# A change to a kernel

A Trainium2 kernel in raw Bass. Each change is traced through the code before it is run; then its result is given, and at the end why.

## The inputs

From the reference program:

~~~python
kernel_name = 'mk_adj_resnorm_d1_adj_r2_a086b0'
_drawn_inputs = setup_inputs
def setup_inputs(seed: int=0):
    np.random.seed(seed)
    _w = jnp.asarray
    def _rec_inputs():
        import jax
        import jax.numpy as jnp
        _gk = jax.random.key(seed)
        x = -0.0005963 + 1.001 * jax.random.normal(jax.random.fold_in(_gk, 1), (2048, 256), jnp.float32)
        _a = jax.random.bernoulli(jax.random.fold_in(_gk, 2), 0.00195312, (2048, 2048))
        _a = jnp.logical_or(_a, jnp.swapaxes(_a, -1, -2))
        _a = jnp.logical_or(_a, jnp.eye(2048, dtype=bool))
        _af = _a.astype(jnp.float32)
        adj = _af
        return (x, adj)
    x, adj = _rec_inputs()
    def _L0_gnn_setup():
        import jax, jax.numpy as jnp
        import numpy as np
        N = 3072
        D_IN = 256
        D_OUT = 256
        DENSITY = 0.005
        key = jax.random.key(seed)
        ks = jax.random.split(key, 12)
        x = jax.random.normal(ks[0], (N, D_IN), dtype=jnp.float32)
        adj_a = (jax.random.uniform(ks[1], (N, N)) < DENSITY).astype(jnp.float32)
        adj_b = (jax.random.uniform(ks[2], (N, N)) < DENSITY).astype(jnp.float32)
        W_sa = jax.random.normal(ks[3], (D_IN, D_OUT), dtype=jnp.float32) * (1.414 / np.sqrt(D_IN + D_OUT))
        a_sa = jax.random.normal(ks[4], (1, 2 * D_OUT), dtype=jnp.float32) * (1.414 / np.sqrt(1 + 2 * D_OUT))
        stdv = 1.0 / np.sqrt(D_OUT)
        W_gcnb = jax.random.uniform(ks[5], (D_IN, D_OUT), minval=-stdv, maxval=stdv, dtype=jnp.float32)
        b_gcnb = jax.random.uniform(ks[6], (D_OUT,), minval=-stdv, maxval=stdv, dtype=jnp.float32)
        s = 1.0 / np.sqrt(2 * D_IN)
        Wa = jax.random.uniform(ks[7], (1, 2 * D_IN), minval=-s, maxval=s, dtype=jnp.float32)
        ba = jax.random.uniform(ks[8], (1,), minval=-s, maxval=s, dtype=jnp.float32)
        Wb = jax.random.uniform(ks[9], (1, 2 * D_IN), minval=-s, maxval=s, dtype=jnp.float32)
        bb = jax.random.uniform(ks[10], (1,), minval=-s, maxval=s, dtype=jnp.float32)
        return {'x': x, 'adj_a': adj_a, 'adj_b': adj_b, 'W_sa': W_sa, 'a_sa': a_sa, 'W_gcnb': W_gcnb, 'b_gcnb': b_gcnb, 'Wa': Wa, 'ba': ba, 'Wb': Wb, 'bb': bb}
    _L0_gnn_all = _L0_gnn_setup()
    _L0_gnn_in = {k: v for k, v in _L0_gnn_all.items() if k in ('W_sa', 'a_sa', 'W_gcnb', 'b_gcnb', 'Wa', 'ba', 'Wb', 'bb')}
    del _L0_gnn_all
    return {'x': x, 'adj': adj, 'L0_gnn_W_sa': _L0_gnn_in['W_sa'], 'L0_gnn_a_sa': _L0_gnn_in['a_sa'], 'L0_gnn_W_gcnb': _L0_gnn_in['W_gcnb'], 'L0_gnn_b_gcnb': _L0_gnn_in['b_gcnb'], 'L0_gnn_Wa': _L0_gnn_in['Wa'], 'L0_gnn_ba': _L0_gnn_in['ba'], 'L0_gnn_Wb': _L0_gnn_in['Wb'], 'L0_gnn_bb': _L0_gnn_in['bb']}
def setup_inputs(seed=0):
    import zlib
    import numpy as np
    out = dict(_drawn_inputs(seed))
    spreads = {}
    factors = {'L0_gnn_a_sa': 2.97, 'L0_gnn_b_gcnb': 8.0, 'L0_gnn_Wa': 2.918}
    for name, (base, spread) in spreads.items():
        noise = np.random.default_rng([zlib.crc32(name.encode()), seed]).standard_normal(out[name].shape)
        drawn = base * np.exp(spread * noise) if base else spread * noise
        out[name] = jnp.asarray(drawn.astype(out[name].dtype))
    for name, factor in factors.items():
        out[name] = (out[name] * factor).astype(out[name].dtype)
    return out
~~~

## The kernel

This version passes the check below.

~~~python
from contextlib import ExitStack
import concourse.bass as bass
from concourse import mybir
P = 128
ALU = mybir.AluOpType
ACT = mybir.ActivationFunctionType
F32 = mybir.dt.float32
F32R = mybir.dt.float32r
BF16 = mybir.dt.bfloat16
SLOPE = 0.01
EPS_ATTN = 1e-5
EPS_NORM = 1e-5
def gnn_layer(nc, x, adj, W_sa, a_sa, W_gcnb, b_gcnb, Wa, ba, Wb, bb, out):
    N, D = x.shape
    TILES = N // P
    KC = D // P
    QB = 4
    QPT = TILES // QB
    QUADS = TILES * QPT
    GT = 2
    QPG = GT * QPT
    GROUPS = TILES // GT
    ROWS = 4
    ADJ_IN, ADJ_TURNED, ADJ_T = 3, 3, 6
    FULL, E = 2, 4
    PRO = 4
    FIRST = PRO
    HEAD = 4
    LAST = TILES - 1
    WARM = (7, 1, 1)
    PAIRS = TILES // 2
    LINE = 16
    C_LR = D
    C_G = D + LINE
    C_NBR = C_G + D
    C_OWN = C_NBR + 2
    WC = 2 * (D + LINE)
    G_COLS, E_COLS = D + 4, D + 2
    FW = 2 * D + LINE
    LO_PASS = slice(0, D)
    HI_PASS_G = slice(D, 2 * D + 4)
    HI_PASS_E = slice(D, 2 * D + 2)
    FEAT = slice(0, D)
    SMALL_HI = slice(D, D + 2)
    SMALL_LO = slice(D + 2, D + 4)
    SCALE_HI, SCALE_LO = 2 * D, 2 * D + 1
    with ExitStack() as ctx:
        def sb(name, shape, dt=F32):
            return ctx.enter_context(nc.sbuf_tensor(name, shape, dt))
        def psum(name):
            return ctx.enter_context(nc.psum_tensor(name, [P, 512], F32))
        def sem(name):
            return ctx.enter_context(nc.semaphore(name))
        ident = sb("ident", [P, P])
        w_raw = sb("w_raw", [P, KC, WC])
        w_hi = sb("w_hi", [P, KC, WC], F32R)
        w_lo = sb("w_lo", [P, KC, WC], F32R)
        gate_rows = sb("gate_rows", [4 * KC, P])
        bias_row = sb("bias_row", [P, D])
        x_in = sb("x_in", [P, PAIRS, 2, D])
        score_n99 = sb("score_n99", [P, TILES, 2])
        small_g = sb("small_g", [P, TILES, 4])
        node_scale = sb("node_scale", [P, TILES, 1])
        row_eps = sb("row_eps", [P, TILES])
        sl_row = sb("sl_row", [P, N])
        sl_tiles = sb("sl_tiles", [TILES, P])
        sl_dram = nc.dram_tensor("sl_dram", [TILES, P], F32, kind="Internal").ap()
        h = sb("h", [P, TILES, FW], F32R)
        y = sb("y", [P, TILES, FW], F32R)
        adj_in = sb("adj_in", [P, ADJ_IN, N], BF16)
        adj_turned = sb("adj_turned", [P, ADJ_TURNED, TILES, P], BF16)
        expo = sb("expo", [P, 2, TILES, GT * P])
        adjT = sb("adjT", [P, ADJ_T, QB * P], F32R)
        e_full = sb("e_full", [P, FULL, QB * P])
        e_hi = sb("e_hi", [P, E, QB * P], F32R)
        e_lo = sb("e_lo", [P, E, QB * P], F32R)
        a_spread = expo[:, 1, 0:2].rearrange("p k i -> p (k i)")
        xT_hi = e_hi[:, 2:4].rearrange("p e (t d) -> p (e t) d", d=D)
        xT_lo = e_lo[:, 2:4].rearrange("p e (t d) -> p (e t) d", d=D)
        row = sb("row", [P, ROWS, D])
        gates = sb("gates", [P, 2, 4])
        stats = sb("stats", [P, 2, 6])
        moments = sb("moments", [P, ROWS, 2])
        rstd = sb("rstd", [P, 2, 1])
        norm_consts = sb("norm_consts", [P, 2])
        gate_bias = sb("gate_bias", [P, 2])
        tr = [psum(f"tr{i}") for i in range(4)]
        acc_e = [psum(f"acc_e{i}") for i in range(2)]
        acc_g = [psum(f"acc_g{i}") for i in range(2)]
        def bank_g(t):
            return acc_e[t % 2] if 2 <= t < HEAD else acc_g[t % 2]
        def bank_e(t):
            return acc_g[t % 2] if t < 2 else acc_e[t % 2]
        w_sa_in = sem("w_sa_in")
        w_gcnb_in = sem("w_gcnb_in")
        gate_rows_in = sem("gate_rows_in")
        a_in = sem("a_in")
        biases_in = sem("biases_in")
        x_loaded = [sem(f"x_loaded{i}") for i in range(PAIRS)]
        adj_loaded = [sem(f"adj_loaded{i}") for i in range(ADJ_IN)]
        turned = [sem(f"turned{i}") for i in range(ADJ_TURNED)]
        stored = [sem(f"stored{i}") for i in range(ROWS)]
        ident_zero = sem("ident_zero")
        ident_ready = sem("ident_ready")
        nbr_lo_ready = sem("nbr_lo_ready")
        small_g_ready = sem("small_g_ready")
        gate_cols_tr = sem("gate_cols_tr")
        warm_ready = sem("warm_ready")
        score_w = sem("score_w")
        w_sa_hi = sem("w_sa_hi")
        w_sa_lo = sem("w_sa_lo")
        w_gcnb_hi = sem("w_gcnb_hi")
        w_gcnb_lo = sem("w_gcnb_lo")
        small_hi = sem("small_hi")
        score_w_lo = sem("score_w_lo")
        gate_w_lo = sem("gate_w_lo")
        xT_tr = sem("xT_tr")
        xT_hi_ready = sem("xT_hi_ready")
        xT_lo_ready = sem("xT_lo_ready")
        proj_e_done = sem("proj_e_done")
        proj_g_done = sem("proj_g_done")
        node_scale_ready = sem("node_scale_ready")
        h_hi_ready = sem("h_hi_ready")
        h_lo_ready = sem("h_lo_ready")
        scale_col_hi = sem("scale_col_hi")
        scale_col_lo = sem("scale_col_lo")
        y_hi_ready = sem("y_hi_ready")
        y_lo_ready = sem("y_lo_ready")
        sl_tr = sem("sl_tr")
        sl_spread = sem("sl_spread")
        sl_tiles_tr = sem("sl_tiles_tr")
        sl_tiles_ready = sem("sl_tiles_ready")
        sl_in_dram = sem("sl_in_dram")
        sl_loaded = sem("sl_loaded")
        cols_ready = sem("cols_ready")
        row_scale_exp = sem("row_scale_exp")
        expo_ready = sem("expo_ready")
        adjT_ready = [sem(f"adjT_ready{i}") for i in range(2)]
        e_ready = sem("e_ready")
        e_hi_ready = sem("e_hi_ready")
        e_lo_ready = sem("e_lo_ready")
        adj_mm_done = sem("adj_mm_done")
        mm_done = sem("mm_done")
        last_mm_done = sem("last_mm_done")
        logit_part = sem("logit_part")
        logit_ready = sem("logit_ready")
        den_part = sem("den_part")
        den_ready = sem("den_ready")
        gate_tanh = sem("gate_tanh")
        den_inv_ready = sem("den_inv_ready")
        gate_ready = sem("gate_ready")
        coef_ready = sem("coef_ready")
        g_scaled = sem("g_scaled")
        bias_added = sem("bias_added")
        z_part = sem("z_part")
        z_ready = sem("z_ready")
        z_tanh = sem("z_tanh")
        y_ready = sem("y_ready")
        stats_ready = sem("stats_ready")
        mom_ready = sem("mom_ready")
        norm_consts_ready = sem("norm_consts_ready")
        var_ready = sem("var_ready")
        rstd_ready = sem("rstd_ready")
        out_ready = sem("out_ready")
        x_pairs = x.rearrange("(n s p) d -> n p s d", s=2, p=P)
        adj_rows = adj.rearrange("(t p) j -> t p j", p=P)
        out_rows = out.rearrange("(t p) d -> t p d", p=P)
        LOADED = 16
        BIASES = 3 * LOADED
        SPREAD, SPREAD_AT = 2, HEAD
        sl_banks = [tr[1], tr[2]]
        block = ctx.enter_context(nc.Block())
        def node_tiles():
            return range(HEAD, TILES - 2)
        @block.sync
        def _(sp):
            nc.sync.dma_start(x_in[:, 0], x_pairs[0]).then_inc(x_loaded[0], 16)
            nc.sync.dma_start(gate_rows[0:2 * KC, :],
                              Wa.rearrange("o (c p) -> (o c) p", p=P)).then_inc(gate_rows_in, 16)
            nc.sync.dma_start(gate_rows[2 * KC:4 * KC, :],
                              Wb.rearrange("o (c p) -> (o c) p", p=P)).then_inc(gate_rows_in, 16)
            nc.sync.dma_start(a_spread, a_sa.partition_broadcast(P)).then_inc(a_in, 16)
            for n in range(1, PAIRS):
                if n >= 2:
                    sp.wait_ge(x_loaded[n - 2], LOADED)
                nc.sync.dma_start(x_in[:, n], x_pairs[n]).then_inc(x_loaded[n], 16)
            nc.sync.dma_start(bias_row[:], b_gcnb.partition_broadcast(P)).then_inc(biases_in, 16)
            nc.sync.dma_start(gate_bias[:, 0:1], ba.partition_broadcast(P)).then_inc(biases_in, 16)
            nc.sync.dma_start(gate_bias[:, 1:2], bb.partition_broadcast(P)).then_inc(biases_in, 16)
            def turn_adj(t):
                sp.wait_ge(adj_loaded[t % ADJ_IN], LOADED * (t // ADJ_IN + 1))
                if t >= ADJ_TURNED:
                    for parity in range(2):
                        sp.wait_ge(adjT_ready[parity], QPT // 2 * (t - ADJ_TURNED + 1))
                nc.sync.dma_start_transpose(adj_turned[:, t % ADJ_TURNED],
                                            adj_in[:, t % ADJ_IN]).then_inc(turned[t % ADJ_TURNED], 16)
            def store_row(t):
                sp.wait_ge(out_ready, t + 1)
                nc.sync.dma_start(out_rows[t], row[:, t % ROWS]).then_inc(stored[t % ROWS], 16)
            for t in range(2 * ADJ_TURNED):
                turn_adj(t)
            for t in range(TILES):
                store_row(t)
                if t + 2 * ADJ_TURNED < TILES:
                    turn_adj(t + 2 * ADJ_TURNED)
            for s in range(ROWS):
                sp.wait_ge(stored[s], LOADED * (TILES // ROWS))
        @block.gpsimd
        def _(pool):
            nc.gpsimd.memset(ident[:], 0.0).then_inc(ident_zero, 1)
            pool.wait_ge(ident_zero, 1)
            nc.gpsimd.affine_select(out=ident[:], in_=ident[:], compare_op=ALU.not_equal, fill=1.0, base=0,
                                    pattern=[[-1, P]], channel_multiplier=1).then_inc(ident_ready, 1)
            nc.gpsimd.memset(norm_consts[:, 0:1], EPS_NORM).then_inc(norm_consts_ready, 1)
            nc.gpsimd.memset(norm_consts[:, 1:2], -0.5).then_inc(norm_consts_ready, 1)
            pool.wait_ge(norm_consts_ready, 2)
            def load_adj(t):
                if t >= ADJ_IN:
                    pool.wait_ge(turned[t % ADJ_TURNED], LOADED * (t // ADJ_TURNED))
                nc.gpsimd.dma_start(adj_in[:, t % ADJ_IN], adj_rows[t]).then_inc(adj_loaded[t % ADJ_IN], 16)
            def deviation(t):
                pool.wait_ge(mom_ready, t + 1)
                nc.gpsimd.tensor_tensor(rstd[:, t % 2], moments[:, t % ROWS, 1:2], norm_consts[:, 0:1],
                                        ALU.add).then_inc(var_ready, 1)
                pool.wait_ge(var_ready, t + 1)
                nc.gpsimd.tensor_tensor(rstd[:, t % 2], rstd[:, t % 2], norm_consts[:, 1:2],
                                        ALU.pow).then_inc(rstd_ready, 1)
            def normalise(t):
                deviation(t)
                pool.wait_ge(rstd_ready, t + 1)
                nc.gpsimd.tensor_scalar(row[:, t % ROWS], row[:, t % ROWS], moments[:, t % ROWS, 0:1], rstd[:, t % 2],
                                        ALU.subtract, ALU.mult).then_inc(out_ready, 1)
            pool.wait_ge(w_gcnb_hi, 1)
            nc.gpsimd.tensor_tensor(w_lo[:, :, C_G:C_G + D], w_raw[:, :, C_G:C_G + D],
                                    w_hi[:, :, C_G:C_G + D].bitcast(F32), ALU.subtract).then_inc(w_gcnb_lo, 1)
            pool.wait_ge(w_sa_hi, 1)
            nc.gpsimd.tensor_tensor(w_lo[:, :, 0:D], w_raw[:, :, 0:D], w_hi[:, :, 0:D].bitcast(F32),
                                    ALU.subtract).then_inc(w_sa_lo, 1)
            for t, pair in ((0, 2), (1, 4)):
                pool.wait_ge(x_loaded[pair], LOADED)
                load_adj(t)
            for t in range(2, 2 * ADJ_IN):
                load_adj(t)
            pool.wait_ge(sl_tiles_ready, 1)
            nc.gpsimd.dma_start(sl_dram, sl_tiles[:]).then_inc(sl_in_dram, 16)
            pool.wait_ge(sl_in_dram, LOADED)
            rest = slice(SPREAD * GT * P, N)
            nc.gpsimd.dma_start(sl_row[:, rest],
                                sl_dram.rearrange("t p -> (t p)")[rest].partition_broadcast(P)).then_inc(sl_loaded, 16)
            for t in range(LAST):
                if t + 2 * ADJ_IN < TILES:
                    load_adj(t + 2 * ADJ_IN)
                normalise(t)
            deviation(LAST)
        @block.tensor
        def _(pe):
            def transpose_x(t):
                if t % 2 == 0:
                    pe.wait_ge(x_loaded[t // 2], LOADED)
                if t >= PRO:
                    pe.wait_ge(xT_lo_ready, t - PRO + 1)
                if t == SPREAD_AT + 5:
                    pe.wait_ge(sl_spread, 1)
                for k in range(KC):
                    last = nc.tensor.transpose(tr[t % PRO][:, k * P:(k + 1) * P],
                                               x_in[:, t // 2, t % 2, k * P:(k + 1) * P], ident[:])
                last.then_inc(xT_tr, 1)
            def project_g(t):
                begin_g(t)
                end_g(t)
            def begin_g(t):
                pe.wait_ge(xT_hi_ready, t + 1)
                if HEAD <= t < HEAD + 2:
                    pe.wait_ge(h_lo_ready, t - HEAD + 1)
                if t >= HEAD:
                    pe.wait_ge(y_lo_ready, t - 1)
                if t == 0:
                    pe.wait_ge(w_gcnb_hi, 1)
                    pe.wait_ge(small_hi, 1)
                multiply_hi(bank_g(t), xT_hi, t, C_G, G_COLS, True)
                pe.wait_ge(xT_lo_ready, t + 1)
                multiply_hi(bank_g(t), xT_lo, t, C_G, G_COLS, False)
            def end_g(t):
                if t == 0:
                    pe.wait_ge(w_gcnb_lo, 1)
                    pe.wait_ge(gate_w_lo, 1)
                multiply_lo(bank_g(t), t, C_G, G_COLS).then_inc(proj_g_done, 1)
            def project_e(t):
                if t < HEAD:
                    pe.wait_ge(y_lo_ready, t + 1)
                else:
                    pe.wait_ge(h_lo_ready, t - 1)
                if t == 0:
                    pe.wait_ge(w_sa_hi, 1)
                    pe.wait_ge(small_hi, 2)
                multiply_hi(bank_e(t), xT_hi, t, 0, E_COLS, True)
                multiply_hi(bank_e(t), xT_lo, t, 0, E_COLS, False)
                if t == 0:
                    pe.wait_ge(w_sa_lo, 1)
                    pe.wait_ge(score_w_lo, 1)
                multiply_lo(bank_e(t), t, 0, E_COLS).then_inc(proj_e_done, 1)
            def multiply_hi(ps, xt, t, col, cols, first):
                for k in range(KC):
                    nc.tensor.matmul(ps[:, 0:cols], xt[:, t % PRO, k * P:(k + 1) * P], w_hi[:, k, col:col + cols],
                                     start=(first and k == 0), stop=False)
            def multiply_lo(ps, t, col, cols):
                for k in range(KC):
                    last = nc.tensor.matmul(ps[:, 0:cols], xT_hi[:, t % PRO, k * P:(k + 1) * P],
                                            w_lo[:, k, col:col + cols], start=False, stop=(k == KC - 1))
                return last
            def keep_busy(count):
                for _ in range(count):
                    nc.tensor.matmul(acc_g[1][:], e_hi[:, 0, 0:P], e_hi[:, 0, 0:4 * P], start=True, stop=True)
            pe.wait_ge(warm_ready, 1)
            keep_busy(WARM[0])
            pe.wait_ge(ident_ready, 1)
            transpose_x(0)
            keep_busy(WARM[1])
            transpose_x(1)
            pe.wait_ge(gate_rows_in, 2 * LOADED)
            nc.tensor.transpose(tr[3][:, 0:4 * KC], gate_rows[:], ident[0:4 * KC, 0:4 * KC]).then_inc(gate_cols_tr, 1)
            keep_busy(WARM[2])
            begin_g(0)
            begin_g(1)
            transpose_x(2)
            end_g(0)
            pe.wait_ge(gate_w_lo, 1)
            transpose_x(3)
            end_g(1)
            project_g(2)
            project_g(3)
            project_e(0)
            transpose_x(4)
            project_e(1)
            transpose_x(5)
            project_e(2)
            project_e(3)
            def spread_sl(grp):
                for k in range(GT):
                    last = nc.tensor.transpose(sl_banks[grp][:, k * P:(k + 1) * P],
                                               score_n99[:, GT * grp + k, 0:1].broadcast_to([P, P]), ident[:])
                last.then_inc(sl_tr, 1)
            def node_tile(t):
                transpose_x(t + 2)
                project_g(t)
                if t == SPREAD_AT:
                    pe.wait_ge(h_lo_ready, GT)
                    pe.wait_ge(xT_lo_ready, t + 2)
                    spread_sl(0)
                project_e(t)
            for t in node_tiles():
                node_tile(t)
            def multiply_adj(n):
                tile, q = n // QPT, n % QPT
                ps_g = acc_g[tile % 2]
                if q == 0 and tile >= 2:
                    pe.wait_ge(g_scaled, tile - 1)
                pe.wait_ge(adjT_ready[n % 2], n // 2 + 1)
                for b in range(QB):
                    j = q * QB + b
                    blk = adjT[:, n % ADJ_T, b * P:(b + 1) * P]
                    if j == TILES - 1:
                        nc.tensor.matmul(ps_g[:, FEAT], blk, y[:, j, LO_PASS], start=False, stop=False,
                                         skip_group_check=True)
                    last = nc.tensor.matmul(ps_g[:, 0:D + 4], blk, y[:, j, HI_PASS_G], start=(j == 0),
                                            stop=(j == TILES - 1))
                    if j < TILES - 1:
                        last = nc.tensor.matmul(ps_g[:, FEAT], blk, y[:, j, LO_PASS], start=False, stop=False,
                                                skip_group_check=True)
                last.then_inc(adj_mm_done, 1)
            def multiply_e(n):
                tile, q = n // QPT, n % QPT
                ps_e = acc_e[tile % 2]
                if q == 0 and tile >= 2:
                    pe.wait_ge(z_ready, tile - 1)
                pe.wait_ge(e_hi_ready, n + 1)
                for b in range(QB):
                    j = q * QB + b
                    blk = e_hi[:, n % E, b * P:(b + 1) * P]
                    nc.tensor.matmul(ps_e[:, 0:D + 2], blk, h[:, j, HI_PASS_E], start=(j == 0), stop=False)
                    if tile < LAST:
                        nc.tensor.matmul(ps_e[:, FEAT], blk, h[:, j, LO_PASS], start=False, stop=False,
                                         skip_group_check=True)
                pe.wait_ge(e_lo_ready, n + 1)
                for b in range(QB):
                    j = q * QB + b
                    last = nc.tensor.matmul(ps_e[:, 0:D + 2], e_lo[:, n % E, b * P:(b + 1) * P], h[:, j, HI_PASS_E],
                                            start=False, stop=(j == TILES - 1))
                last.then_inc(mm_done, 1)
            def multiply_e_rest(n):
                q = n % QPT
                for b in range(QB):
                    j = q * QB + b
                    last = nc.tensor.matmul(tr[3][:, 0:D], e_hi[:, n % E, b * P:(b + 1) * P], h[:, j, LO_PASS],
                                            start=(j == 0), stop=(j == TILES - 1))
                return last
            for t in (TILES - 2, LAST):
                project_g(t)
                project_e(t)
            pe.wait_ge(y_lo_ready, LAST)
            pe.wait_ge(nbr_lo_ready, 1)
            for n in range(QPT - 1):
                multiply_adj(n)
            pe.wait_ge(h_lo_ready, TILES)
            nc.tensor.transpose(tr[0][0:TILES, 0:P], score_n99[:, :, 0], ident[:]).then_inc(sl_tiles_tr, 1)
            spread_sl(1)
            pe.wait_ge(y_lo_ready, TILES)
            pe.wait_ge(nbr_lo_ready, 2)
            multiply_adj(QPT - 1)
            pe.wait_ge(scale_col_lo, 1)
            for n in range(QUADS):
                if QPT <= n + 1 < QUADS:
                    multiply_adj(n + 1)
                multiply_e(n)
            for n in range(QUADS - QPT, QUADS):
                last = multiply_e_rest(n)
            last.then_inc(last_mm_done, 1)
        @block.scalar
        def _(act):
            def split_x(t):
                act.wait_ge(xT_tr, t + 1)
                if t >= PRO:
                    act.wait_ge(proj_e_done, t - PRO + 1)
                nc.scalar.copy(xT_hi[:, t % PRO], tr[t % PRO][:, 0:D]).then_inc(xT_hi_ready, 1)
            def scale_node(t):
                act.wait_ge(proj_e_done, t + 1)
                nc.scalar.activation(node_scale[:, t], bank_e(t)[:, C_LR + 1:C_LR + 2], ACT.Exp,
                                     scale=-SLOPE).then_inc(node_scale_ready, 1)
            def take_h(t):
                act.wait_ge(node_scale_ready, t + 1)
                nc.scalar.mul(h[:, t, D:2 * D], bank_e(t)[:, 0:D], node_scale[:, t, 0:1]).then_inc(h_hi_ready, 1)
            def take_y(t):
                act.wait_ge(proj_g_done, t + 1)
                nc.scalar.copy(y[:, t, D:2 * D + 2], bank_g(t)[:, 0:D + 2]).then_inc(y_hi_ready, 1)
            def first_exponential(j):
                act.wait_ge(h_lo_ready, j + 1)
                nc.scalar.activation(expo[:, 0, j], sl_row[:, 0:GT * P], ACT.Exp,
                                     bias=score_n99[:, j, 1:2]).then_inc(expo_ready, 1)
            def node_tile(t):
                if t == SPREAD_AT + 1:
                    act.wait_ge(sl_spread, 1)
                take_y(t)
                split_x(t + 2)
                if t == SPREAD_AT:
                    act.wait_ge(sl_tr, 1)
                    nc.scalar.copy(sl_row[:, 0:GT * P], sl_banks[0][:, 0:GT * P]).then_inc(sl_spread, 1)
                scale_node(t)
                take_h(t)
                if t > SPREAD_AT:
                    first_exponential(t - SPREAD_AT - 1)
            nc.scalar.dma_start(w_raw[:, :, C_G:C_G + D],
                                W_gcnb.rearrange("(k p) d -> p k d", p=P)).then_inc(w_gcnb_in, 16)
            nc.scalar.dma_start(w_raw[:, :, 0:D], W_sa.rearrange("(k p) d -> p k d", p=P)).then_inc(w_sa_in, 16)
            split_x(0)
            act.wait_ge(w_gcnb_in, LOADED)
            nc.scalar.copy(w_hi[:, :, C_G:C_G + D], w_raw[:, :, C_G:C_G + D]).then_inc(w_gcnb_hi, 1)
            split_x(1)
            act.wait_ge(w_sa_in, LOADED)
            nc.scalar.copy(w_hi[:, :, 0:D], w_raw[:, :, 0:D]).then_inc(w_sa_hi, 1)
            split_x(2)
            take_y(0)
            split_x(3)
            take_y(1)
            take_y(2)
            take_y(3)
            scale_node(0)
            take_h(0)
            split_x(4)
            scale_node(1)
            take_h(1)
            split_x(5)
            for t in range(2, HEAD):
                scale_node(t)
                take_h(t)
            for t in node_tiles():
                node_tile(t)
            def exponentiate(grp, part):
                each = TILES // QPG
                for j in range(each * part, each * part + each):
                    last = nc.scalar.activation(expo[:, grp % 2, j], sl_row[:, GT * P * grp:GT * P * (grp + 1)],
                                                ACT.Exp, bias=score_n99[:, j, 1:2])
                last.then_inc(expo_ready, each)
            def copy_adjT(n):
                tile, q = n // QPT, n % QPT
                if q == 0:
                    act.wait_ge(turned[tile % ADJ_TURNED], LOADED * (tile // ADJ_TURNED + 1))
                if n >= ADJ_T:
                    act.wait_ge(adj_mm_done, n - ADJ_T + 1)
                    act.wait_ge(e_ready, n - ADJ_T + 1)
                nc.scalar.copy(adjT[:, n % ADJ_T].rearrange("p (b i) -> p b i", b=QB),
                               adj_turned[:, tile % ADJ_TURNED, q * QB:(q + 1) * QB]).then_inc(adjT_ready[0], 1)
            def round_e(n):
                act.wait_ge(e_ready, n + 1)
                if n >= E:
                    act.wait_ge(mm_done, n - E + 1)
                nc.scalar.copy(e_hi[:, n % E], e_full[:, n % FULL]).then_inc(e_hi_ready, 1)
            def tanh_gates(tile):
                slot = tile % 2
                act.wait_ge(logit_ready, tile + 1)
                nc.scalar.activation(gates[:, slot, 0:2], gates[:, slot, 0:2], ACT.Tanh,
                                     scale=0.5).then_inc(gate_tanh, 1)
            def scale_g(tile):
                slot = tile % 2
                act.wait_ge(gate_ready, tile + 1)
                if tile >= ROWS:
                    act.wait_ge(stored[tile % ROWS], LOADED * (tile // ROWS))
                nc.scalar.mul(row[:, tile % ROWS], acc_g[slot][:, FEAT], gates[:, slot, 1:2]).then_inc(g_scaled, 1)
            def tanh_z(tile):
                act.wait_ge(z_ready, tile + 1)
                r = row[:, tile % ROWS]
                nc.scalar.activation(r, r, ACT.Tanh, scale=0.5).then_inc(z_tanh, 1)
            copy_adjT(0)
            take_y(TILES - 2)
            scale_node(TILES - 2)
            take_h(TILES - 2)
            take_y(LAST)
            copy_adjT(2)
            scale_node(LAST)
            take_h(LAST)
            nc.scalar.copy(h[:, :, SCALE_HI], node_scale[:, :, 0]).then_inc(scale_col_hi, 1)
            round_e(0)
            for j in range(TILES - 3 - SPREAD_AT, TILES - 2):
                first_exponential(j)
            round_e(1)
            for j in range(TILES - 2, TILES):
                first_exponential(j)
            act.wait_ge(sl_tr, 2)
            nc.scalar.copy(sl_row[:, GT * P:2 * GT * P], sl_banks[1][:, 0:GT * P]).then_inc(sl_spread, 1)
            nc.scalar.activation(row_eps[:], score_n99[:, :, 0], ACT.Exp,
                                 scale=-SLOPE / (1.0 - SLOPE)).then_inc(row_scale_exp, 1)
            copy_adjT(4)
            act.wait_ge(sl_spread, 2)
            for n in range(QUADS):
                tile, k = n // QPT, n % QPT
                if n + 5 < QUADS and n % 2 == 1:
                    copy_adjT(n + 5)
                if n + 2 < QUADS:
                    round_e(n + 2)
                if k == 0 and tile > 0:
                    tanh_gates(tile - 1)
                if k == 1 and tile > 0:
                    scale_g(tile - 1)
                if n == QPG:
                    act.wait_ge(sl_loaded, LOADED)
                if n + QPG < QUADS:
                    exponentiate(n // QPG + 1, n % QPG)
                if k == 2 and tile > 0:
                    tanh_z(tile - 1)
            tanh_gates(LAST)
            scale_g(LAST)
            tanh_z(LAST)
        @block.vector
        def _(dve):
            def split_x(t):
                dve.wait_ge(xT_hi_ready, t + 1)
                nc.vector.tensor_tensor(xT_lo[:, t % PRO], tr[t % PRO][:, 0:D], xT_hi[:, t % PRO].bitcast(F32),
                                        ALU.subtract).then_inc(xT_lo_ready, 1)
            def take_h(t):
                dve.wait_ge(h_hi_ready, t + 1)
                nc.vector.tensor_scalar(score_n99[:, t], bank_e(t)[:, C_LR:C_LR + 2], SLOPE - 1.0, None, ALU.mult)
                nc.vector.scalar_tensor_tensor(out=h[:, t, 0:D], in0=bank_e(t)[:, 0:D], scalar=node_scale[:, t, 0:1],
                                               in1=h[:, t, D:2 * D].bitcast(F32),
                                               op0=ALU.mult, op1=ALU.subtract).then_inc(h_lo_ready, 1)
            def take_y(t):
                dve.wait_ge(y_hi_ready, t + 1)
                nc.vector.tensor_copy(small_g[:, t], bank_g(t)[:, D:D + 4]).then_inc(small_g_ready, 1)
                nc.vector.tensor_tensor(y[:, t, LO_PASS], bank_g(t)[:, FEAT], y[:, t, D:2 * D].bitcast(F32),
                                        ALU.subtract).then_inc(y_lo_ready, 1)
            def rest_nbr(first, end):
                dve.wait_ge(small_g_ready, end)
                nc.vector.tensor_tensor(y[:, first:end, 2 * D + 2:2 * D + 4], small_g[:, first:end, 0:2],
                                        y[:, first:end, 2 * D:2 * D + 2].bitcast(F32),
                                        ALU.subtract).then_inc(nbr_lo_ready, 1)
            def node_tile(t):
                take_y(t)
                split_x(t + 2)
                take_h(t)
            nc.vector.memset(e_hi[:, 0].bitcast(F32), 0.0).then_inc(warm_ready, 1)
            split_x(0)
            gate_cols = tr[3][:, 0:4 * KC].rearrange("p (b o k) -> p k o b", b=2, o=2)
            gate_w_hi = w_hi[:, :, C_NBR:C_NBR + 4].rearrange("p k (o b) -> p k o b", o=2)
            dve.wait_ge(gate_cols_tr, 1)
            nc.vector.tensor_copy(gate_w_hi, gate_cols).then_inc(small_hi, 1)
            dve.wait_ge(small_hi, 1)
            nc.vector.tensor_tensor(w_lo[:, :, C_NBR:C_NBR + 4].rearrange("p k (o b) -> p k o b", o=2),
                                    gate_cols, gate_w_hi.bitcast(F32), ALU.subtract).then_inc(gate_w_lo, 1)
            split_x(1)
            def multiply_a(k, side):
                nc.vector.tensor_tensor_reduce(
                    out=e_full[:, k, side * D:(side + 1) * D], in0=w_raw[:, k, 0:D],
                    in1=a_spread[:, side * D:(side + 1) * D], scale=1.0, scalar=0.0, op0=ALU.mult, op1=ALU.add,
                    accum_out=w_raw[:, k, C_LR + side:C_LR + side + 1]).then_inc(score_w, 1)
            dve.wait_ge(w_sa_in, LOADED)
            dve.wait_ge(a_in, LOADED)
            multiply_a(0, 0)
            multiply_a(0, 1)
            split_x(2)
            multiply_a(1, 0)
            multiply_a(1, 1)
            split_x(3)
            dve.wait_ge(score_w, 2 * KC)
            nc.vector.tensor_copy(w_hi[:, :, C_LR:C_LR + 2], w_raw[:, :, C_LR:C_LR + 2]).then_inc(small_hi, 1)
            dve.wait_ge(small_hi, 2)
            nc.vector.tensor_tensor(w_lo[:, :, C_LR:C_LR + 2], w_raw[:, :, C_LR:C_LR + 2],
                                    w_hi[:, :, C_LR:C_LR + 2].bitcast(F32), ALU.subtract).then_inc(score_w_lo, 1)
            for t in range(HEAD):
                take_y(t)
            take_h(0)
            split_x(4)
            take_h(1)
            split_x(5)
            for t in range(2, HEAD):
                take_h(t)
            for t in node_tiles():
                node_tile(t)
            def mask_e(n):
                tile, q, grp = n // QPT, n % QPT, n // QPG
                dve.wait_ge(adjT_ready[n % 2], n // 2 + 1)
                dve.wait_ge(expo_ready, TILES * grp + QB * (q + 1))
                if n >= FULL:
                    dve.wait_ge(e_lo_ready, n - FULL + 1)
                nc.vector.scalar_tensor_tensor(
                    out=e_full[:, n % FULL].rearrange("p (b i) -> p b i", b=QB),
                    in0=adjT[:, n % ADJ_T].bitcast(F32).rearrange("p (b i) -> p b i", b=QB), scalar=0.0,
                    in1=expo[:, grp % 2, q * QB:(q + 1) * QB, (tile % GT) * P:(tile % GT + 1) * P],
                    op0=ALU.not_equal, op1=ALU.min).then_inc(e_ready, 1)
            def copy_adjT(n):
                tile, q = n // QPT, n % QPT
                if q == 1:
                    dve.wait_ge(turned[tile % ADJ_TURNED], LOADED * (tile // ADJ_TURNED + 1))
                if n >= ADJ_T:
                    dve.wait_ge(adj_mm_done, n - ADJ_T + 1)
                nc.vector.tensor_copy(adjT[:, n % ADJ_T].rearrange("p (b i) -> p b i", b=QB),
                                      adj_turned[:, tile % ADJ_TURNED, q * QB:(q + 1) * QB]).then_inc(adjT_ready[1], 1)
            def rest_e(n):
                if n >= E:
                    dve.wait_ge(mm_done, n - E + 1)
                dve.wait_ge(e_hi_ready, n + 1)
                nc.vector.tensor_tensor(e_lo[:, n % E], e_full[:, n % FULL], e_hi[:, n % E].bitcast(F32),
                                        ALU.subtract).then_inc(e_lo_ready, 1)
            def add_logits(tile):
                slot = tile % 2
                dve.wait_ge(adj_mm_done, QPT * (tile + 1))
                nc.vector.tensor_tensor(gates[:, slot, 0:2], acc_g[slot][:, SMALL_LO],
                                        small_g[:, tile, 2:4],
                                        ALU.add).then_inc(logit_part, 1)
                dve.wait_ge(logit_part, tile + 1)
                nc.vector.tensor_tensor(gates[:, slot, 0:2], acc_g[slot][:, SMALL_HI], gates[:, slot, 0:2],
                                        ALU.add).then_inc(logit_ready, 1)
            def make_gates(tile):
                gate = gates[:, tile % 2]
                dve.wait_ge(gate_tanh, tile + 1)
                nc.vector.tensor_scalar(gate[:, 0:2], gate[:, 0:2], 0.5, 0.5, ALU.mult, ALU.add).then_inc(gate_ready, 1)
            def invert_den(tile):
                slot, done = tile % 2, tile + 1
                gate = gates[:, slot]
                dve.wait_ge(mm_done, QPT * (tile + 1))
                nc.vector.tensor_tensor(gate[:, 2:3], acc_e[slot][:, D:D + 1],
                                        row_eps[:, tile:tile + 1], ALU.add).then_inc(den_part, 1)
                dve.wait_ge(den_part, done)
                nc.vector.tensor_tensor(gate[:, 2:3], acc_e[slot][:, D + 1:D + 2], gate[:, 2:3],
                                        ALU.add).then_inc(den_ready, 1)
                dve.wait_ge(den_ready, done)
                nc.vector.reciprocal(gate[:, 2:3], gate[:, 2:3]).then_inc(den_inv_ready, 1)
            def make_attention_coef(tile):
                done, gate = tile + 1, gates[:, tile % 2]
                dve.wait_ge(den_inv_ready, done)
                dve.wait_ge(gate_ready, done)
                nc.vector.tensor_tensor(gate[:, 3:4], gate[:, 2:3], gate[:, 0:1], ALU.mult).then_inc(coef_ready, 1)
            def add_bias(tile):
                slot, done = tile % 2, tile + 1
                dve.wait_ge(g_scaled, done)
                r = row[:, tile % ROWS]
                nc.vector.scalar_tensor_tensor(out=r, in0=bias_row[:], scalar=gates[:, slot, 1:2], in1=r,
                                               op0=ALU.mult, op1=ALU.add).then_inc(bias_added, 1)
            def add_attention(tile, ready):
                slot, done = tile % 2, tile + 1
                dve.wait_ge(coef_ready, done)
                dve.wait_ge(bias_added, done)
                r = row[:, tile % ROWS]
                nc.vector.scalar_tensor_tensor(out=r, in0=acc_e[slot][:, FEAT], scalar=gates[:, slot, 3:4], in1=r,
                                               op0=ALU.mult, op1=ALU.add).then_inc(ready, 1)
            def add_residual(tile):
                slot, done = tile % 2, tile + 1
                r = row[:, tile % ROWS]
                dve.wait_ge(z_tanh, done)
                nc.vector.scalar_tensor_tensor(out=r, in0=r, scalar=0.5, in1=x_in[:, tile // 2, tile % 2],
                                               op0=ALU.mult, op1=ALU.add).then_inc(y_ready, 1)
                dve.wait_ge(y_ready, done)
                nc.vector.bn_stats(stats[:, slot], r).then_inc(stats_ready, 1)
                dve.wait_ge(stats_ready, done)
                nc.vector.bn_aggr(moments[:, tile % ROWS], stats[:, slot]).then_inc(mom_ready, 1)
            copy_adjT(1)
            take_y(TILES - 2)
            rest_nbr(0, LAST)
            take_h(TILES - 2)
            take_y(LAST)
            rest_nbr(LAST, TILES)
            mask_e(0)
            take_h(LAST)
            dve.wait_ge(scale_col_hi, 1)
            nc.vector.tensor_tensor(h[:, :, SCALE_LO], node_scale[:, :, 0], h[:, :, SCALE_HI].bitcast(F32),
                                    ALU.subtract).then_inc(scale_col_lo, 1)
            copy_adjT(3)
            mask_e(1)
            rest_e(0)
            rest_e(1)
            mask_e(2)
            dve.wait_ge(sl_tiles_tr, 1)
            nc.vector.tensor_copy(sl_tiles[:], tr[0][0:TILES, 0:P]).then_inc(sl_tiles_ready, 1)
            for n in range(QUADS):
                tile, k = n // QPT, n % QPT
                if n + 3 < QUADS:
                    mask_e(n + 3)
                if n + 2 < QUADS:
                    rest_e(n + 2)
                if n % 2 == 0 and n + 5 < QUADS:
                    copy_adjT(n + 5)
                if n == 2:
                    dve.wait_ge(biases_in, BIASES)
                    for b in range(2):
                        nc.vector.tensor_scalar(small_g[:, :, 2 + b], small_g[:, :, 2 + b], gate_bias[:, b:b + 1], None,
                                                ALU.add).then_inc(cols_ready, 1)
                    dve.wait_ge(row_scale_exp, 1)
                    nc.vector.tensor_scalar(row_eps[:], row_eps[:], EPS_ATTN, None, ALU.mult).then_inc(cols_ready, 1)
                    dve.wait_ge(cols_ready, 3)
                if k == 0 and tile > 0:
                    invert_den(tile - 1)
                    make_gates(tile - 1)
                if k == 1 and tile > 0:
                    make_attention_coef(tile - 1)
                    add_bias(tile - 1)
                    add_attention(tile - 1, z_ready)
                if k == 3 and tile > 0:
                    add_residual(tile - 1)
                if k == 3:
                    add_logits(tile)
            make_gates(LAST)
            add_bias(LAST)
            invert_den(LAST)
            make_attention_coef(LAST)
            add_attention(LAST, z_part)
            dve.wait_ge(last_mm_done, 1)
            dve.wait_ge(z_part, 1)
            nc.vector.scalar_tensor_tensor(out=row[:, LAST % ROWS], in0=tr[3][:, 0:D], scalar=gates[:, LAST % 2, 3:4],
                                           in1=row[:, LAST % ROWS], op0=ALU.mult, op1=ALU.add).then_inc(z_ready, 1)
            add_residual(LAST)
            r = row[:, LAST % ROWS]
            dve.wait_ge(rstd_ready, TILES)
            nc.vector.tensor_scalar(r, r, moments[:, LAST % ROWS, 0:1], rstd[:, LAST % 2],
                                    ALU.subtract, ALU.mult).then_inc(out_ready, 1)
_INS = ['x', 'adj', 'L0_gnn_W_sa', 'L0_gnn_a_sa', 'L0_gnn_W_gcnb', 'L0_gnn_b_gcnb',
        'L0_gnn_Wa', 'L0_gnn_ba', 'L0_gnn_Wb', 'L0_gnn_bb']
_OUTS = [((2048, 256), 'float32')]
def kernel(**inputs):
    import numpy as _np
    import concourse.bacc as _bacc
    from concourse import mybir as _mybir
    from concourse.bass_utils import run_bass_kernel_spmd as _run
    nc = _bacc.Bacc("TRN2", target_bir_lowering=False, num_devices=1)
    arrays, args = {}, []
    for name in _INS:
        a = _np.ascontiguousarray(inputs[name])
        arrays[f"in_{name}_dram"] = a
        args.append(nc.dram_tensor(f"in_{name}_dram", a.shape, _mybir.dt.from_np(a.dtype), kind="ExternalInput").ap())
    for i, (shape, dtype) in enumerate(_OUTS):
        dt = _mybir.dt.from_np(_np.dtype(dtype))
        args.append(nc.dram_tensor(f"out_{i}_dram", shape, dt, kind="ExternalOutput").ap())
    gnn_layer(nc, *args)
    r = _run(nc, [arrays], core_ids=[0])
    return r.results[0]["out_0_dram"]
~~~

## The check

Each version is built for the chip and then run in the instruction-level simulator with its race detector on. The run must end, and the outputs must be finite and agree with the reference within bounds. A version can fail by a data race, a semaphore race, a deadlock, NaN or inf, wrong values, a read of memory that it has not written, or a refusal by the build. The simulator fills memory that was never written with NaN and refuses most reads of bytes that still belong to an earlier tile.

## Change 1, to the kernel above

~~~diff
--- before.py
+++ after.py
@@ -340,16 +340,18 @@
                     last = nc.tensor.transpose(sl_banks[grp][:, k * P:(k + 1) * P],
                                                score_n99[:, GT * grp + k, 0:1].broadcast_to([P, P]), ident[:])
                 last.then_inc(sl_tr, 1)
-            def node_tile(t):
+            def node_pair(t):
                 transpose_x(t + 2)
-                project_g(t)
-                if t == SPREAD_AT:
-                    pe.wait_ge(h_lo_ready, GT)
-                    pe.wait_ge(xT_lo_ready, t + 2)
-                    spread_sl(0)
-                project_e(t)
-            for t in node_tiles():
-                node_tile(t)
+                transpose_x(t + 3)
+                for u in (t, t + 1):
+                    project_g(u)
+                    if u == SPREAD_AT:
+                        pe.wait_ge(h_lo_ready, GT)
+                        pe.wait_ge(xT_lo_ready, SPREAD_AT + 2)
+                        spread_sl(0)
+                    project_e(u)
+            for t in range(HEAD, TILES - 2, 2):
+                node_pair(t)
             def multiply_adj(n):
                 tile, q = n // QPT, n % QPT
                 ps_g = acc_g[tile % 2]
~~~

### Trace

1. The diff has one hunk, on the tensor queue.
- `node_tile(t)` becomes `node_pair(t)`: `transpose_x(t + 2)` and `transpose_x(t + 3)` come first, then `project_g(u)` and `project_e(u)` for u = t, t+1. It touches `tr[0..3]`, `x_in`, `xT_tr`, `xT_lo_ready`, `sl_spread` and the `acc` banks.
- The spread wait is rewritten as `SPREAD_AT + 2`. It touches `tr[1]` and `sl_tr`.
- The loop becomes `range(HEAD, TILES - 2, 2)`.

2. Coverage. N = 2048, so TILES = 16, and the loop takes t = 4, 6, 8, 10, 12. Transposes run 6,7 / 8,9 / 10,11 / 12,13 / 14,15. Projections run 4 through 13, and the unchanged tail does 14 and 15. Every tile appears once and in ascending order, so `xT_tr`, `proj_g_done` and `proj_e_done` keep the same meaning per count. The projections keep their g, e, g, e order. The only real motion is that odd transposes 7, 9, 11, 13, 15 now precede g and e of the even tile.

3. Is the source of an early odd transpose loaded? Only an even t waits on `x_loaded[t // 2]`. Transpose 7 reads `x_in[:, 3, 1]`, and transpose 6, just before it, waited on `x_loaded[3]` for 16. For 15 the pair is 7, waited on at 14. The sync queue issues these loads waiting only on earlier x loads, so nothing circular enters.

4. Could an early transpose overwrite a `tr` bank still being read? Transpose 7 writes `tr[3]`, last holding x tile 3. `pe.wait_ge(xT_lo_ready, t - PRO + 1)` asks for 4. The vector `split_x(3)` gives the fourth increment, after itself waiting on `xT_hi_ready` 4, so both the scalar read and the vector read of `tr[3]` are over. Transpose 11 waits for 8 (tile 7 read, same bank), and transpose 15 waits for 12 (tile 11). The gate columns in `tr[3]` were closed earlier by `pe.wait_ge(gate_w_lo, 1)` before transpose 3. No bank is written by TensorE while another engine reads it.

5. The spread uses `tr[1]`. With u = 4, the queue order is transposes 6 (`tr[2]`) and 7 (`tr[3]`), g(4), then `h_lo_ready` 2, `xT_lo_ready` 6, and the spread. Before the change the value was t + 2 with t = 4, also 6. Tile 5 was the last in `tr[1]`, and count 6 means it was fully read. The score columns 0 and 1 read by the spread are written by the vector `take_h`. That write carries no increment, but the following vector instruction increments `h_lo_ready`, and this relation is untouched.

6. Does transpose 9 now clobber the spread before it is copied? It moved from the old tile 7 to pair 6 and writes `tr[1]`. `if t == SPREAD_AT + 5` is t = 9, so `sl_spread` 1 is waited on inside `transpose_x` and travels with it. The scalar copy of `sl_banks[0]` carries that increment. The guard moved together with the write.

7. Can that earlier wait deadlock? Scalar reaches the copy in its tile 4: `take_y(4)` needs `proj_g_done` 5, `split_x(6)` needs `xT_tr` 7 and `proj_e_done` 3, then `sl_tr` 1. All of these come from pair 4 or earlier. Pair 6 may therefore block on it without being needed for it. The spread's own waits, `xT_lo_ready` 6 and `h_lo_ready` 2, are met by head work on the vector queue.

8. Deadlock over the pair's front waits, first trip: `xT_lo_ready` 3 and 4 come from `split_x(2)` and `split_x(3)` in the head. Pair 6 asks 5 and 6, from head splits 4 and 5. These vector splits need scalar `split_x(4)` and `split_x(5)`, hence `proj_e_done` 1 and 2, both issued before pair 4.

9. Middle trip, pair 8. Transpose 10 asks 7, given by `split_x(6)` in vector tile 4 after `take_y(4)`. Transpose 11 asks 8, given by `split_x(7)` in vector tile 5, behind `take_h(4)` and `take_y(5)`. These need projections 4 and g(5), done in pair 4, and scalar `split_x(7)`, which needs `xT_tr` 8 and `proj_e_done` 4. All are earlier on the tensor queue. Scalar tile 5 also has `sl_spread` 1 at its head, covered in step 7.

10. Last trip, pair 12. Transpose 15 asks 12, from `split_x(11)` in vector tile 9, needing e(8) and g(9). Pair 8 issued both. In general the `xT_lo_ready` wait of transpose t+3 needs only g up to t-3 and e up to t-4, while projections up to t-1 are already queued.

11. Projections within a pair. g(5) waits `xT_hi_ready` 6 and `y_lo_ready` 4, and `h_lo_ready` 2 because HEAD <= 5 < HEAD + 2. g(13) waits `xT_hi_ready` 14: scalar `split_x(13)` is in tile 11 behind `take_y(11)` and tile 10's e work, all issued in pair 10. e(13) waits `h_lo_ready` 12. All use u correctly as the argument.

12. Did anything rely on `xT_tr` implying a finished projection? Previously transpose 7 followed e(4); now it does not. The slot reuse in `xT_hi` is guarded separately: scalar `split_x(7)` has `act.wait_ge(proj_e_done, t - PRO + 1)`, i.e. 4, so e(3), the last reader of slot 3, is over. For tile 15 it asks 12, so e(11) is over. The vector write of `xT_lo` follows `xT_hi_ready`, behind that same wait. The e projection of a tile follows its g on the tensor queue, and the Trainium skill's TensorE page says matmuls complete in program order, so both are covered.

13. After the loop, `spread_sl(1)` writes `tr[2]` (last tile 14) and the score transpose writes `tr[0]` (last tile 12). Both sit behind `h_lo_ready` 16, which follows the vector splits of 14 and 15 in that queue. `multiply_e_rest` in `tr[3]` is far later still. Nothing changed there.

14. Operands, dtypes, shapes and start/stop flags are the old ones. Transposes target `tr` banks only, so they cannot disturb open groups in the `acc` banks between g and e. No wait was dropped.

15. Weighing: every removed line returns with equal values, and the moved odd transposes carry their guards. The riskiest new access is transpose 9 writing `tr[1]` before g(6), closed by the `sl_spread` wait at `t == SPREAD_AT + 5` together with `xT_lo_ready` 6. The forecast is a pass.

Verdict before the run: it passes the check (chance of passing: 96 in 100).

### Result

The version passed the check. It also gave the right result on a Trainium2 chip.

## Why change 1 passed

A near version failed with a data race:

~~~text
PsumBankConflict: PSUM bank conflict (core 0): PE WRITE(tr1) and the earlier Activation READ(tr1) both use PSUM bank 1, partitions 0-31, and nothing orders them: the earlier instruction is Activation instruction #18 and engine PE is only synchronized with Activation instructions through #17.
Prior Instruction I-2189 : ACT TensorCopy wait:S[proj_e_done]>=2 out=[dt.float32r@e_hi_set+1280:[[2048, 128], [1, 256]]] in=[dt.float32@tr1_set:[[512, 128], [1, 256]]]  update:S[xT_hi_ready]++1
[cut]
~~~

From that version to this one:

~~~diff
--- before.py
+++ after.py
@@ -348,4 +348,5 @@
                     if u == SPREAD_AT:
                         pe.wait_ge(h_lo_ready, GT)
+                        pe.wait_ge(xT_lo_ready, SPREAD_AT + 2)
                         spread_sl(0)
                     project_e(u)
~~~

The weakest place is `spread_sl(0)`, which writes `tr[1]` just after x tile 5 was transposed there. Scalar reads that bank in `split_x(5)`, then vector does. The line `pe.wait_ge(xT_lo_ready, SPREAD_AT + 2)` asks for 6. Vector's sixth increment comes from its own `split_x(5)`, which first waits for `xT_hi_ready` 6, so both readers are finished.

The near version lacks only that line. Its other waits before the spread reach just `xT_lo_ready` 5, from `begin_g(4)`, and `h_lo_ready` 2. The latter comes from `take_h(1)`, which both scalar and vector issue before `split_x(5)`. Counting the two scalar DMAs, `take_h(1)` is Activation instruction #17 and `split_x(5)` is #18, the read of `tr1` with `proj_e_done` at 2 that the message names. The unordered tensor write is likely the spread's first transpose; the printed part does not show it.

The deciding rule is in the message and in the Trainium skill's PSUM page: two engines must be kept apart on the same bank and 32-partition quadrant.

The moved transposes keep their guards inside `transpose_x`: `xT_lo_ready` at `t - PRO + 1` for the bank's previous tile, and `sl_spread` for transpose 9 over the spread. Their front waits are all met by work already queued on tensor.

The trace in hindsight. The forecast was right. Step 5 decided it: it set `xT_lo_ready` 6 against tile 5, the last in `tr[1]`, which is exactly the pair that the near version's message reports. Step 6 closed the other side of that bank, transpose 9 after the spread. The pass settles for the simulator the deadlock questions of steps 7 to 10, and the chip run gave the right result too. Step 15 called transpose 9 the riskiest access; removing its `sl_spread` guard was not run.

To carry over. When transposes are hoisted past a one-off write into a shared PSUM bank, check the one-off write against the bank's last readers on every engine, and the next transpose against the one-off's reader. A wait on a nearby semaphore may stop one instruction short.
